# A change to a kernel

A Trainium2 kernel in raw Bass. Each change is traced through the code before it is run; then its result is given, and at the end why.

## The inputs

From the reference program:

~~~python
kernel_name = 'mk_gnn_preln_d1_gnn_r8_5e6148'
~~~

The reference program's inputs, by name, type and shape:

~~~text
x: float32 [12500, 32]
src: int32 [400000]
dst: int32 [400000]
edge_attr_16: float32 [400000, 16]
edge_type_8: int32 [400000]
node_type_4: int32 [12500]
L0_gnn_hetero_w: float32 [4, 32, 32]
L0_gnn_hetero_b: float32 [4, 32]
L0_gnn_edge_type_emb: float32 [8, 16]
L0_gnn_edge_attr_w: float32 [16, 16]
L0_gnn_att_w: float32 [96, 1]
L0_gnn_lin_w: float32 [48, 32]
~~~

## The kernel

This version passes the check below. Parts that the changes do not touch are left out, as marked.

~~~python
import concourse.bass as bass
from concourse import mybir
from contextlib import ExitStack
N_NODES = 12500
N_EDGES = 400000
F_IN = 32
F_EDGE = 16
N_NODE_TYPES = 4
N_EDGE_TYPES = 8
SLOPE = 0.2
P = 128
EPP = N_EDGES // P
NPP = -(-N_NODES // P)
N_PAD = P * NPP
T = 25
CHUNKS = EPP // T
U = 5
ITERS = CHUNKS // U
G = 5
TG = T // G
YW = F_IN + 2
VW = F_IN + 1
RW = F_IN + 3
META = 3 * T + 1
BIG = 3.0e38
ROUND = 12582912.0
N7 = 7
NODE_ITERS = NPP // N7
MB = N7 * N_NODE_TYPES
SRCH = 4
S_PAD = SRCH * ITERS
BLK = 625
NBLK = N_EDGES // BLK
def gnn_kernel(nc, x, meta, dst_rows, dst_blocks, dst_tmajor, dst_last_of_block, row_edges, row_last, edge_attr_t, node_type,
               hetero_wT, hetero_bT, edge_type_emb, edge_attr_w, att_w, lin_w, out):
    fp32, bf16, i32 = mybir.dt.float32, mybir.dt.bfloat16, mybir.dt.int32
    ALU, ACT, AX = mybir.AluOpType, mybir.ActivationFunctionType, mybir.AxisListType
    ds = bass.ds
    table_dram = nc.dram_tensor("table_dram", (N_PAD, YW), fp32, kind="Internal").ap()
    dst_hi_dram = nc.dram_tensor("dst_hi_dram", (CHUNKS, T * P), bf16, kind="Internal").ap()
    rows_dram = nc.dram_tensor("rows_dram", (N_EDGES, RW), fp32, kind="Internal").ap()
    rows_pm = rows_dram.rearrange("(p e) f -> p e f", p=P)
    ctx = ExitStack()
    with ctx:
        def sb(name, shape, dt=fp32):
            return ctx.enter_context(nc.sbuf_tensor(name, shape, dt))
        def sem(name):
            return ctx.enter_context(nc.semaphore(name))
        ident = sb("ident", [P, P])
        part = sb("part", [P, 1])
        free98 = sb("free98", [P, NPP])
        free128 = sb("free128", [P, P])
        node_id = sb("node_id", [P, S_PAD])
# ... lines 54 to 74 left out
        last_rows = node_buf[:].rearrange("p (n f) -> p n f", f=RW)
# ... lines 76 to 85 left out
        dst_f = sb("dst_f", [P, EPP])
        hi_f = sb("hi_f", [P, EPP])
# ... lines 88 to 119 left out
        cnt = sb("cnt", [P, NPP])
# ... lines 121 to 123 left out
        pos = sb("pos", [P, NPP], i32)
        redge_i = sb("redge_i", [P, 4], i32)
        redge = sb("redge", [P, 4])
# ... lines 127 to 129 left out
        head_idx = sb("head_idx", [P, 2], i32)
        own = sb("own", [P, RW])
        tails = sb("tails", [P, RW])
        contrib = sb("contrib", [P, P])
        mtail = sb("mtail", [P, P])
        wtail = sb("wtail", [P, P])
        wtailT = sb("wtailT", [P, P])
        fix = sb("fix", [P, 4])
        joined = sb("joined", [P, RW])
        scale = sb("scale", [P, 2, NPP])
        def bank(name, n=1):
            return ctx.enter_context(nc.psum_tensor(name, [P, n, 512], fp32))
        ps_attr = bank("ps_attr", 2)
        ps_msg = bank("ps_msg", 2)
        ps_pick = bank("ps_pick", 2)
        ps_misc = bank("ps_misc", 2)
        ps_hmT = [ps_attr, ps_pick]
# ... lines 147 to 168 left out
        table_out = sem("table_out")
# ... lines 170 to 172 left out
        gather_turns = sem("gather_turns")
# ... lines 174 to 194 left out
        head_idx_ready = sem("head_idx_ready")
        own_in = sem("own_in")
        tails_in = sem("tails_in")
        mtail_mm = sem("mtail_mm")
        targs_ready = sem("targs_ready")
        texp_done = sem("texp_done")
        wtailT_mm = sem("wtailT_mm")
        wtailT_sb = sem("wtailT_sb")
        tsum_mm = sem("tsum_mm")
        joined_ready = sem("joined_ready")
        joined_out = sem("joined_out")
        last_in = sem("last_in")
        out_ready = sem("out_ready")
        out_done = sem("out_done")
        def count(n):
            return n + 1
        def start_at_one(eng, *sems):
            for s in sems:
                eng.sem_inc(s, 1)
        block = ctx.enter_context(nc.Block())
        @block.sync
        def _(sp):
            def load_hib(c, u):
                sp.dma_start(hib_sb[u][:], dst_hi_dram[ds(c, 1), :].rearrange("a e -> (a e)")
                             .partition_broadcast(P)).then_inc(hib_in[u], 16)
            def load_attr(c, u):
                sp.dma_start(attr_sb[u][:], edge_attr_t[:, ds(c, 1), :].rearrange("k a m -> k (a m)")).then_inc(
                    attr_in[u], 16)
            sp.dma_start(x_sb[:], x).then_inc(x_in, 16)
            sp.dma_start(ntype[:], node_type).then_inc(x_in, 16)
            for dst, src in ((scores_w[:, 0:F_IN], lin_w[0:F_IN, :]),
                             (scores_w[:, F_IN:F_IN + 1], att_w[F_IN:2 * F_IN, :]),
                             (scores_w[:, F_IN + 1:F_IN + 2], att_w[0:F_IN, :]),
                             (het_wT[:], hetero_wT), (het_bT[:], hetero_bT),
                             (emb[:], edge_type_emb.partition_broadcast(P)),
                             (att_type[:], att_w[2 * F_IN:2 * F_IN + F_EDGE, 0].partition_broadcast(P)),
                             (blk_last[:], dst_last_of_block.partition_broadcast(P)),
                             (redge_i[:], row_edges), (rlast_i[:], row_last.partition_broadcast(P))):
                sp.dma_start(dst, src).then_inc(weights_in, 16)
            sp.dma_start(dst_i, dst_tmajor).then_inc(dst_in, 16)
            for u in range(U):
                sp.dma_start(meta_sb[u][:], meta[:, u, :]).then_inc(meta_in[u], 16)
            sp.wait_ge(zeroed, 2)
            for g in range(G):
                k = slice(g * F_EDGE, (g + 1) * F_EDGE)
                sp.dma_start(attr_w[k, k], edge_attr_w).then_inc(diag_in, 16)
                sp.dma_start(msg_w[k, g * VW:g * VW + F_IN], lin_w[F_IN:F_IN + F_EDGE, :]).then_inc(diag_in, 16)
                sp.dma_start(msg_w[k, g * VW + F_IN:(g + 1) * VW],
                             att_w[2 * F_IN + F_EDGE:2 * F_IN + 2 * F_EDGE, :]).then_inc(diag_in, 16)
            for u in range(U):
                load_attr(u, u)
            sp.wait_ge(tab_sb, NODE_ITERS + 2)
            sp.dma_start(table_dram.rearrange("(p n) f -> p n f", p=P), table).then_inc(table_out, 16)
            sp.wait_ge(hi_ready, 1)
            sp.dma_start(dst_hi_dram.rearrange("c (a b) -> (c a b)", a=1).rearrange("(p e) -> p e", p=P),
                         hi_b).then_inc(hi_out, 16)
            sp.dma_start(dst_i, dst_rows).then_inc(dst_in, 16)
            sp.wait_ge(hi_out, 16)
            for u in range(U):
                load_hib(u, u)
            with sp.Fori(1, ITERS) as i:
                for u in range(U):
                    sp.wait_ge(sums_ready, count(i * U + u + 1 - U))
                    sp.dma_start(meta_sb[u][:], meta[:, ds(i * U + u, 1), :].rearrange("p a m -> p (a m)")).then_inc(
                        meta_in[u], 16)
                    load_hib(i * U + u, u)
                    load_attr(i * U + u, u)
            for u in range(U):
                sp.wait_ge(stored[u], 16 * ITERS)
            sp.dma_start(tails[:], rows_pm[:, EPP - 1, :]).then_inc(tails_in, 16)
            sp.wait_ge(out_ready, 1)
            sp.dma_start(out, h[:]).then_inc(out_done, 16)
            sp.wait_ge(out_done, 16)
            sp.wait_ge(table_out, 16)
        @block.gpsimd
        def _(pool):
            nc.gpsimd.memset(attr_w[:], 0.0).then_inc(zeroed, 1)
            nc.gpsimd.memset(msg_w[:], 0.0).then_inc(zeroed, 1)
            nc.gpsimd.memset(ident[:], 0.0).then_inc(consts, 1)
            pool.wait_ge(consts, 1)
            nc.gpsimd.affine_select(out=ident[:], in_=ident[:], compare_op=ALU.not_equal, fill=1.0, base=0,
                                    pattern=[[-1, P]], channel_multiplier=1).then_inc(consts, 1)
            for tile, base, step, mult in ((part, 0, 0, 1), (free98, 0, 1, 0), (free128, 0, 1, 0),
                                           (node_id, 0, 1, NPP), (types8, 0, 1, 0),
                                           (group_row, 0, -N_NODE_TYPES, 1)):
                nc.gpsimd.iota(tile[:], [[step, tile.shape[1]]], base=base, channel_multiplier=mult,
                               allow_small_or_imprecise_dtypes=True).then_inc(consts, 1)
            pool.wait_ge(table_out, 16)
            with pool.Fori(0, ITERS) as i:
                for u in range(U):
                    pool.wait_ge(meta_in[u], (i + 1) * 16)
                    pool.sem_inc(gather_turns, 1)
                    for t in range(T):
                        nc.gpsimd.indirect_dma_start(
                            gath[u][:, t, :], None, table_dram,
                            bass.IndirectOffsetOnAxis(ap=meta_sb[u][:, t:t + 1], axis=0)).then_inc(gathered[u], 16)
                    if u < SRCH:
                        pool.wait_ge(blk_idx_ready, i * SRCH + u + 1)
                        pool.sem_inc(gather_turns, 1)
                        nc.gpsimd.indirect_dma_start(
                            blk[u], None, dst_blocks,
                            bass.IndirectOffsetOnAxis(ap=blk_idx[u][:], axis=0)).then_inc(blk_in[u], 16)
            pool.wait_ge(head_idx_ready, 1)
            for u in range(U):
                pool.wait_ge(stored[u], 16 * ITERS)
            nc.gpsimd.indirect_dma_start(own[:], None, rows_dram,
                                         bass.IndirectOffsetOnAxis(ap=head_idx[:, 0:1], axis=0)).then_inc(own_in, 16)
            pool.wait_ge(joined_ready, 1)
            nc.gpsimd.indirect_dma_start(rows_dram, bass.IndirectOffsetOnAxis(ap=head_idx[:, 1:2], axis=0),
                                         joined[:], None, bounds_check=N_EDGES - 1, oob_is_err=False).then_inc(
                joined_out, 16)
            pool.wait_ge(joined_out, 16)
            for n in range(NPP):
                nc.gpsimd.indirect_dma_start(
                    last_rows[:, n, :], None, rows_dram,
                    bass.IndirectOffsetOnAxis(ap=pos[:, n:n + 1], axis=0)).then_inc(last_in, 16)
        @block.scalar
        def _(act):
            start_at_one(act, hmT_sb, rows_sums)
            act.wait_ge(node_w_mm, 1)
            nc.scalar.copy(node_w[:], ps_misc[:, 0, 0:YW])
            nc.scalar.copy(node_b[:], ps_misc[0:MB, 0, YW:2 * YW]).then_inc(node_w_sb, 1)
            act.wait_ge(var_ready, 1)
            nc.scalar.sqrt(stat[:, 3, :], stat[:, 2, :]).then_inc(dev_ready, 1)
            with act.Fori(0, NODE_ITERS // 2) as i:
                for k in range(2):
                    n = i * 2 + k
                    act.wait_ge(hmT_mm, n + 1)
                    act.wait_ge(tab_mm, n + 1)
                    for b, w in enumerate((4 * P, 3 * P)):
                        last = nc.scalar.copy(hmT[k][:, b * 4 * P:b * 4 * P + w], ps_hmT[k][:, b, 0:w])
                    last.then_inc(hmT_sb, 1)
            act.wait_ge(half_ready, 1)
            act.wait_ge(head_counted, 1)
            act.wait_ge(weights_in, 10 * 16)
            with act.Fori(0, ITERS) as i:
                for u in range(U):
                    c = i * U + u
                    if u < SRCH:
                        k = i * SRCH + u
                        nc.scalar.activation(sign[:, 0:NBLK - 1], blk_last[:, 0:NBLK - 1], ACT.Sign,
                                             bias=node_half[:, ds(k, 1)], scale=-1.0,
                                             accum_out=sign_sum[u][:]).then_inc(act_step, 1)
                        act.wait_ge(act_step, k + 1)
                        nc.scalar.activation(blk_idx[u][:], sign_sum[u][:], ACT.Copy, bias=(NBLK - 1) / 2,
                                             scale=0.5).then_inc(blk_idx_ready, 1)
                        nc.scalar.copy(blk_sign[:, ds(k, 1)], sign_sum[u][:])
                    act.wait_ge(attr_mm, c + 1)
                    act.wait_ge(eae_ready, count(c))
                    nc.scalar.mul(eae_s[:], ps_attr[0:G * F_EDGE, :, 0:TG * P // 2], SLOPE).then_inc(eae_scaled, 1)
                    act.wait_ge(args_ready, c + 1)
                    nc.scalar.activation(wts[:], args[:], ACT.Exp).then_inc(exp_done, 1)
                    nc.scalar.copy(rows[u][:, :, VW], mrun[:, 1:T + 1])
                    nc.scalar.copy(rows[u][:, :, VW + 1], dstc[:, 1:T + 1])
                    act.wait_ge(exp_done, c + 1)
                    act.wait_ge(sums_ready, count(c))
                    nc.scalar.copy(keep[:, :, 1:T + 1], wts[:, 1:2, :].broadcast_to([P, VW, T])).then_inc(
                        keep_ready, 1)
                    act.wait_ge(sums_ready, count(c + 1))
                    nc.scalar.copy(rows[u][:, :, 0:VW], sums[:, :, 1:T + 1].rearrange("p f t -> p t f")).then_inc(
                        rows_sums, 1)
                    act.wait_ge(rows_sums, count(c + 1))
                    act.dma_start(rows_pm[:, ds(c * T, T), :], rows[u][:]).then_inc(stored[u], 16)
                for u in range(SRCH):
                    act.wait_ge(blk_in[u], (i + 1) * 16)
                    act.sem_inc(act_turns, 1)
                    last = nc.scalar.activation(blk_trash[u], blk[u], ACT.Sign,
                                                bias=node_half[:, ds(i * SRCH + u, 1)], scale=-1.0,
                                                accum_out=in_sign[:, ds(i * SRCH + u, 1)])
                last.then_inc(in_counted, 1)
                for u in range(U):
                    act.wait_ge(stored[u], (i + 1) * 16)
            act.wait_ge(targs_ready, 1)
            nc.scalar.activation(wtail[:], mtail[:], ACT.Exp)
            nc.scalar.activation(fix[:, 2:3], fix[:, 1:2], ACT.Exp).then_inc(texp_done, 1)
        @block.tensor
        def _(pe):
            pe.sem_inc(tab_mm, 2)
            start_at_one(pe, pick_mm, msg_mm)
            pe.wait_ge(weights_in, 10 * 16)
            nc.tensor.matmul(ps_misc[:, 0, 0:YW], het_wT[:], scores_w[:], start=True, stop=True)
            pe.wait_ge(node_b7_ready, 1)
            nc.tensor.matmul(ps_misc[0:MB, 0, YW:2 * YW], het_bT7[:].rearrange("f a b -> f (a b)"), scores_w[:],
                             start=True, stop=True).then_inc(node_w_mm, 1)
            pe.wait_ge(consts, 2)
            pe.wait_ge(node_w_sb, 1)
            pe.wait_ge(node_b7_ready, 2)
            def transposes(n, k):
                pe.wait_ge(hm_ready, n + 1)
                if not isinstance(n, int) or n:
                    pe.wait_ge(hmT_sb, n)
                    pe.wait_ge(maskT_sb, n)
                nc.tensor.transpose(ps_msg[0:MB, k, 0:P], hmask[k][:], ident[:])
                for j in range(N7):
                    last = nc.tensor.transpose(ps_hmT[k][:, j // 4, j % 4 * P:(j % 4 + 1) * P], hm[k][:, j, :],
                                               ident[:])
                last.then_inc(hmT_mm, 1)
            def products(n, k):
                pe.wait_ge(hmT_sb, count(n + 1))
                pe.wait_ge(maskT_sb, count(n + 1))
                pe.wait_ge(tab_sb, n + 1)
                nc.tensor.matmul(ps_misc[:, k, 0:N7 * YW], maskT[k][:], node_b7[:].rearrange("p a b -> p (a b)"),
                                 start=True, stop=False)
                for j in range(N7):
                    last = nc.tensor.matmul(ps_misc[:, k, j * YW:(j + 1) * YW], hmT[k][:, j * P:(j + 1) * P],
                                            node_w[:], start=False, stop=(j == N7 - 1))
                last.then_inc(tab_mm, 1)
# ... lines 402 to 404 left out
                products(i * 2, 0)
                transposes(i * 2 + 2, 0)
                products(i * 2 + 1, 1)
            transposes(NODE_ITERS - 1, 1)
            products(NODE_ITERS - 2, 0)
            products(NODE_ITERS - 1, 1)
            pe.wait_ge(s_parts, 1)
            pe.wait_ge(diag_in, 3 * G * 16)
            with pe.Fori(0, ITERS) as i:
                for u in range(U):
                    c = i * U + u
                    pe.wait_ge(attr_in[u], (i + 1) * 16)
                    pe.wait_ge(eae_ready, count(c))
                    for b in range(2):
                        last = nc.tensor.matmul(ps_attr[0:G * F_EDGE, b, 0:TG * P // 2], attr_w[:],
                                                attr_sb[u][:, b * (TG * P // 2):(b + 1) * (TG * P // 2)],
                                                start=True, stop=True)
                    last.then_inc(attr_mm, 1)
                    pe.wait_ge(onehot_ready, c + 1)
                    for g in range(TG):
                        pe.wait_ge(picked, count((c * TG + (g - 1 if g else 0)) * G))
                        for j in range(G):
                            t = g * G + j
# ... lines 428 to 431 left out
                        last.then_inc(pick_mm, 1)
                    pe.wait_ge(eae_ready, count(c + 1))
                    pe.wait_ge(msg_added, count(c))
                    eae_flat = eae[:].rearrange("k a b -> k (a b)")
                    for g in range(TG):
                        last = nc.tensor.matmul(ps_msg[:, g // 3, g % 3 * G * VW:(g % 3 + 1) * G * VW],
                                                eae_flat[:, g * P:(g + 1) * P], msg_w[:], start=True, stop=True)
                    last.then_inc(msg_mm, 1)
            pe.wait_ge(tails_in, 16)
            pe.wait_ge(head_idx_ready, 1)
            nc.tensor.transpose(ps_misc[:, 0, 0:P], mtail[:], ident[:]).then_inc(mtail_mm, 1)
            pe.wait_ge(texp_done, 1)
            nc.tensor.transpose(ps_misc[:, 0, P:2 * P], wtail[:], ident[:]).then_inc(wtailT_mm, 1)
            pe.wait_ge(wtailT_sb, 1)
            nc.tensor.matmul(ps_misc[:, 0, 2 * P:2 * P + VW], wtailT[:], tails[:, 0:VW], start=True,
                             stop=True).then_inc(tsum_mm, 1)
        @block.vector
        def _(dve):
            v = nc.vector
            dve.sem_inc(tab_sb, 2)
            start_at_one(dve, maskT_sb, eae_ready, picked, msg_added, sums_ready)
            steps = [0]
            def done(ins, at=0):
                steps[0] += 1
                ins.then_inc(dve_step, 1)
                dve.wait_ge(dve_step, at + steps[0])
            v.memset(keep[:, :, 0:1], 0.0)
            v.memset(sums[:], 0.0)
            done(v.memset(mrun[:], 0.0))
            dve.wait_ge(weights_in, 10 * 16)
            v.tensor_copy(het_bT7[:], het_bT[:].unsqueeze(1).broadcast_to([F_IN, N7, N_NODE_TYPES])).then_inc(
                node_b7_ready, 1)
            dve.wait_ge(x_in, 32)
# ... lines 465 to 469 left out
            done(v.tensor_reduce(stat[:, 0, :], sq, AX.X, ALU.add))
            v.tensor_scalar(stat[:, 2, :], stat[:, 0, :], 1.0 / F_IN, 1e-5, ALU.mult, ALU.add).then_inc(var_ready, 1)
            done(v.tensor_copy(ntype_f[:], ntype[:]))
            dve.wait_ge(consts, 8)
# ... lines 474 to 486 left out
            def by_type(n, k):
                v.tensor_tensor(hm[k][:].rearrange("p n (k f) -> p n k f", f=F_IN),
                                h[:, ds(n * N7, N7), :].unsqueeze(2).broadcast_to([P, N7, N_NODE_TYPES, F_IN]),
                                tmask[:, ds(n * N7, N7), :].unsqueeze(3).broadcast_to([P, N7, N_NODE_TYPES, F_IN]),
                                ALU.mult)
                v.tensor_copy(hmask[k][:].rearrange("p (n k) -> p n k", k=N_NODE_TYPES),
                              tmask[:, ds(n * N7, N7), :]).then_inc(hm_ready, 1)
            def from_psum(n, k):
                dve.wait_ge(hmT_mm, n + 1)
                dve.wait_ge(tab_mm, n + 1)
                v.tensor_copy(maskT[k][:], ps_msg[0:MB, k, 0:P]).then_inc(maskT_sb, 1)
            def table_rows(n, k):
                dve.wait_ge(tab_mm, n + 3)
                v.tensor_scalar(table[:, ds(n * N7, N7), :],
                                ps_misc[:, k, 0:N7 * YW].rearrange("p (n f) -> p n f", f=YW), 1.0, None,
                                ALU.mult).then_inc(tab_sb, 1)
# ... lines 503 to 521 left out
            v.tensor_copy(s_dst[:, 2, :], s_rest[:]).then_inc(s_parts, 1)
            def div98(to, src, at=0):
                done(v.tensor_scalar(to, src, 1.0 / NPP, 0.5 / NPP - 0.5, ALU.mult, ALU.add), at)
                done(v.tensor_scalar(to, to, ROUND, ROUND, ALU.add, ALU.subtract), at)
            dve.wait_ge(dst_in, 16)
            done(v.tensor_copy(dst_f[:], dst_i))
            div98(hi_f[:], dst_f[:])
            v.tensor_copy(hi_b, hi_f[:]).then_inc(hi_ready, 1)
            done(v.scalar_tensor_tensor(emb_act[:], emb[:], SLOPE, emb[:], ALU.mult, ALU.max))
            done(v.tensor_tensor(emb_act[:], emb_act[:], att_type[:].unsqueeze(1).broadcast_to(
                [P, N_EDGE_TYPES, F_EDGE]), ALU.mult))
            done(v.tensor_reduce(type_score[:], emb_act[:], AX.X, ALU.add))
            v.tensor_scalar(node_half[:], node_id[:], 0.5, None, ALU.add).then_inc(half_ready, 1)
            done(v.tensor_copy(redge[:], redge_i[:]))
            done(v.tensor_copy(rlast[:], rlast_i[:]))
            dve.wait_ge(dst_in, 32)
            done(v.tensor_copy(dst_f[:], dst_i))
            v.tensor_scalar(dst_f[:], dst_f[:], redge[:, 0:1], 0.0, ALU.is_equal, ALU.add,
                            accum_out=head[:, 0:1]).then_inc(head_counted, 1)
            dve.wait_ge(head_counted, 1)
            done(v.scalar_tensor_tensor(head[:, 1:2], part[:], float(EPP), head[:, 0:1], ALU.mult, ALU.add))
            done(v.tensor_scalar(head[:, 1:2], head[:, 1:2], -1.0, None, ALU.add))
            done(v.tensor_tensor(head[:, 2:3], redge[:, 0:1], redge[:, 2:3], ALU.is_equal))
            done(v.tensor_tensor(head[:, 3:4], redge[:, 1:2], redge[:, 3:4], ALU.is_equal))
            done(v.scalar_tensor_tensor(head[:, 3:4], head[:, 0:1], float(EPP), head[:, 3:4], ALU.is_equal, ALU.mult))
            done(v.scalar_tensor_tensor(head[:, 4:5], head[:, 3:4], 0.0, head[:, 2:3], ALU.is_equal, ALU.mult))
            done(v.tensor_scalar(head[:, 5:6], head[:, 4:5], -float(2 ** 21), float(2 ** 21), ALU.mult, ALU.add))
            done(v.tensor_tensor(head[:, 5:6], head[:, 5:6], head[:, 1:2], ALU.add))
            done(v.tensor_copy(head_idx[:, 0:1], head[:, 1:2]))
            done(v.tensor_copy(head_idx[:, 1:2], head[:, 5:6]))
            done(v.tensor_scalar(contrib[:], free128[:], part[:, 0:1], None, ALU.is_lt))
            done(v.scalar_tensor_tensor(contrib[:], rlast[:], redge[:, 0:1], contrib[:], ALU.is_equal, ALU.mult))
            before = steps[0]
            STEPS = 18
            with dve.Fori(0, ITERS) as i:
                for u in range(U):
                    c = i * U + u
                    at = i * (U * STEPS)
                    m = meta_sb[u]
                    dve.wait_ge(hib_in[u], (i + 1) * 16)
                    dve.wait_ge(pick_mm, count(c * TG))
                    v.tensor_scalar(onehot[:], hib_sb[u][:], part[:, 0:1], None, ALU.is_equal).then_inc(
                        onehot_ready, 1)
                    dve.wait_ge(eae_scaled, c + 1)
                    dve.wait_ge(msg_mm, count(c))
                    v.tensor_tensor(eae[:], eae_s[:], ps_attr[0:G * F_EDGE, :, 0:TG * P // 2], ALU.max).then_inc(
                        eae_ready, 1)
                    dve.wait_ge(meta_in[u], (i + 1) * 16)
# ... lines 570 to 602 left out
                    done(v.tensor_tensor(args[:, 1, :], mrun[:, 0:T], pen[:], ALU.add), at)
                    v.tensor_tensor(args[:, 1, :], args[:, 1, :], mrun[:, 1:T + 1], ALU.subtract).then_inc(
                        args_ready, 1)
                    done(v.tensor_copy(terms[:, :, 0:1], sums[:, :, T:T + 1]), at)
# ... lines 607 to 612 left out
                    v.tensor_tensor_scan(sums[:].rearrange("p f t -> p (f t)"), keep[:].rearrange("p f t -> p (f t)"),
                                         terms[:].rearrange("p f t -> p (f t)"), 0.0, ALU.mult,
                                         ALU.add).then_inc(sums_ready, 1)
                    dve.wait_ge(sums_ready, count(c + 1))
            assert steps[0] == before + U * STEPS
            steps[0] = before + U * STEPS * ITERS
            dve.wait_ge(in_counted, ITERS)
            done(v.tensor_scalar(cnt[:], blk_sign[:, 0:NPP], 0.5, (NBLK - 1) / 2, ALU.mult, ALU.add))
            done(v.scalar_tensor_tensor(cnt[:], cnt[:], 2.0 * BLK, in_sign[:, 0:NPP], ALU.mult, ALU.add))
            done(v.tensor_scalar(cnt[:], cnt[:], 0.5, BLK / 2 - 1.0, ALU.mult, ALU.add))
            done(v.tensor_scalar(cnt[:], cnt[:], 0.0, None, ALU.max))
            done(v.tensor_copy(pos[:], cnt[:]))
            dve.wait_ge(tails_in, 16)
            v.tensor_copy(mtail[:], tails[:, VW:VW + 1].broadcast_to([P, P])).then_inc(head_idx_ready, 1)
            dve.wait_ge(mtail_mm, 1)
            done(v.tensor_tensor(mtail[:], ps_misc[:, 0, 0:P], contrib[:], ALU.mult))
            done(v.tensor_scalar(wtailT[:], contrib[:], BIG, BIG, ALU.mult, ALU.subtract))
            done(v.tensor_tensor(mtail[:], mtail[:], wtailT[:], ALU.add))
            done(v.tensor_reduce(fix[:, 0:1], mtail[:], AX.X, ALU.max))
            dve.wait_ge(own_in, 16)
            done(v.tensor_tensor(fix[:, 0:1], fix[:, 0:1], own[:, VW:VW + 1], ALU.max))
            done(v.tensor_tensor(fix[:, 1:2], own[:, VW:VW + 1], fix[:, 0:1], ALU.subtract))
            v.tensor_scalar(mtail[:], mtail[:], fix[:, 0:1], None, ALU.subtract).then_inc(targs_ready, 1)
            dve.wait_ge(wtailT_mm, 1)
            v.tensor_copy(wtailT[:], ps_misc[:, 0, P:2 * P]).then_inc(wtailT_sb, 1)
            v.tensor_copy(joined[:, VW:VW + 1], fix[:, 0:1])
            v.tensor_copy(joined[:, VW + 1:RW], own[:, VW + 1:RW])
            dve.wait_ge(tsum_mm, 1)
            v.scalar_tensor_tensor(joined[:, 0:VW], own[:, 0:VW], fix[:, 2:3], ps_misc[:, 0, 2 * P:2 * P + VW],
                                   ALU.mult, ALU.add).then_inc(joined_ready, 1)
            dve.wait_ge(last_in, 16 * NPP)
            done(v.tensor_tensor(scale[:, 0, :], last_rows[:, :, VW + 1], node_id[:, 0:NPP], ALU.is_equal))
            done(v.tensor_scalar(scale[:, 1, :], last_rows[:, :, F_IN], 1e-16, None, ALU.add))
            done(v.reciprocal(scale[:, 1, :], scale[:, 1, :]))
            done(v.tensor_tensor(scale[:, 0, :], scale[:, 0, :], scale[:, 1, :], ALU.mult))
            done(v.tensor_tensor(h[:], last_rows[:, :, 0:F_IN], scale[:, 0, :].unsqueeze(2).broadcast_to(
                [P, NPP, F_IN]), ALU.mult))
            v.tensor_tensor(h[:], h[:], x_sb[:], ALU.add).then_inc(out_ready, 1)
def kernel(x, src, dst, edge_attr_16, edge_type_8, node_type_4, L0_gnn_hetero_w, L0_gnn_hetero_b,
           L0_gnn_edge_type_emb, L0_gnn_edge_attr_w, L0_gnn_att_w, L0_gnn_lin_w):
    import numpy as np
    import concourse.bacc as bacc
    from concourse.bass_utils import run_bass_kernel_spmd
    x, src, dst = np.asarray(x), np.asarray(src), np.asarray(dst)
    node_type, edge_type = np.asarray(node_type_4), np.asarray(edge_type_8)
    pad = N_PAD - N_NODES
    rows = dst.reshape(P, EPP)
    before = np.full((P, 1), -1, dst.dtype)
    dst_prev = np.concatenate([before, rows], axis=1)
    windows = np.stack([dst_prev[:, c * T:(c + 1) * T + 1] for c in range(CHUNKS)], axis=1)
    meta = np.concatenate([src.reshape(P, CHUNKS, T), windows, edge_type.reshape(P, CHUNKS, T)], axis=2)
    none = np.full((1,), -1, dst.dtype)
    row_edges = np.stack([rows[:, 0], rows[:, -1], np.concatenate([none, rows[:-1, -1]]),
                          np.concatenate([rows[1:, 0], none])], axis=1)
    attr = np.asarray(edge_attr_16).reshape(P, CHUNKS, TG, G, F_EDGE).transpose(3, 4, 1, 2, 0)
    arrays = {
        "x_in": np.concatenate([x, np.zeros((pad, F_IN), x.dtype)]).reshape(P, NPP, F_IN),
        "meta_in": meta,
        "dst_rows_in": rows,
        "dst_blocks_in": dst.reshape(NBLK, BLK),
        "dst_tmajor_in": rows.T.reshape(P, EPP),
        "dst_last_of_block_in": dst[BLK - 1::BLK],
        "row_edges_in": row_edges,
        "row_last_in": rows[:, -1],
        "edge_attr_t_in": attr.reshape(G * F_EDGE, CHUNKS, TG * P),
        "node_type_in": np.concatenate([node_type, np.zeros((pad,), node_type.dtype)]).reshape(P, NPP),
        "hetero_wT_in": np.asarray(L0_gnn_hetero_w).transpose(2, 0, 1).reshape(F_IN, N_NODE_TYPES * F_IN),
        "hetero_bT_in": np.asarray(L0_gnn_hetero_b).T,
        "edge_type_emb_in": np.asarray(L0_gnn_edge_type_emb),
        "edge_attr_w_in": np.asarray(L0_gnn_edge_attr_w),
        "att_w_in": np.asarray(L0_gnn_att_w),
        "lin_w_in": np.asarray(L0_gnn_lin_w),
    }
    nc = bacc.Bacc("TRN2", target_bir_lowering=False, num_devices=1)
    args = []
    for name in list(arrays):
        arrays[name] = np.ascontiguousarray(arrays[name])
        args.append(nc.dram_tensor(name, arrays[name].shape, mybir.dt.from_np(arrays[name].dtype),
                                   kind="ExternalInput").ap())
    out = nc.dram_tensor("out_dram", (P, NPP, F_IN), mybir.dt.float32, kind="ExternalOutput").ap()
    gnn_kernel(nc, *args, out)
    result = run_bass_kernel_spmd(nc, [arrays], core_ids=[0])
    return result.results[0]["out_dram"].reshape(N_PAD, F_IN)[:N_NODES]
~~~

## The check

Each version is built for the chip and then run in the instruction-level simulator with its race detector on. The run must end, and the outputs must be finite and agree with the reference within bounds. A version can fail by a data race, a semaphore race, a deadlock, NaN or inf, wrong values, a read of memory that it has not written, or a refusal by the build. The simulator fills memory that was never written with NaN and refuses most reads of bytes that still belong to an earlier tile.

## Change 1, to the kernel above

~~~diff
--- before.py
+++ after.py
@@ -38,8 +38,10 @@
     ds = bass.ds
     table_dram = nc.dram_tensor("table_dram", (N_PAD, YW), fp32, kind="Internal").ap()
     dst_hi_dram = nc.dram_tensor("dst_hi_dram", (CHUNKS, T * P), bf16, kind="Internal").ap()
-    rows_dram = nc.dram_tensor("rows_dram", (N_EDGES, RW), fp32, kind="Internal").ap()
-    rows_pm = rows_dram.rearrange("(p e) f -> p e f", p=P)
+    rows_dram = nc.dram_tensor("rows_dram", (N_EDGES + N_PAD, RW), fp32, kind="Internal").ap()
+    rows_pm = rows_dram[0:N_EDGES, :].rearrange("(p e) f -> p e f", p=P)
+    rows_after = rows_dram[1:N_EDGES + 1, :].rearrange("(p e) f -> p e f", p=P)
+    node_rows = rows_dram[N_EDGES:N_EDGES + N_PAD, :].rearrange("(p n) f -> p n f", p=P)
     ctx = ExitStack()
     with ctx:
         def sb(name, shape, dt=fp32):
@@ -137,6 +139,14 @@
         fix = sb("fix", [P, 4])
         joined = sb("joined", [P, RW])
         scale = sb("scale", [P, 2, NPP])
+        falls = sb("falls", [P, 2])
+        unsorted = sb("unsorted", [P, 1])
+        unsorted_i = sb("unsorted_i", [P, 1], i32)
+        before_me = sb("before_me", [P, P])
+        tile_rows = sb("tile_rows", [P, RW])
+        next_row = sb("next_row", [P, 2])
+        mg = sb("mg", [P, 8])
+        merge_idx = sb("merge_idx", [P, 2], i32)
         def bank(name, n=1):
             return ctx.enter_context(nc.psum_tensor(name, [P, n, 512], fp32))
         ps_attr = bank("ps_attr", 2)
@@ -202,6 +212,28 @@
         wtailT_sb = sem("wtailT_sb")
         tsum_mm = sem("tsum_mm")
         joined_ready = sem("joined_ready")
+        falls_ready = sem("falls_ready")
+        falls_mm = sem("falls_mm")
+        unsorted_ready = sem("unsorted_ready")
+        pos_ready = sem("pos_ready")
+        join_step = sem("join_step")
+        merge_step = sem("merge_step")
+        last_step = sem("last_step")
+        node_rows_ready = sem("node_rows_ready")
+        node_rows_out = sem("node_rows_out")
+        sp_turns = sem("sp_turns")
+        tile_in = sem("tile_in")
+        merge_keys = sem("merge_keys")
+        merge_keys_mm = sem("merge_keys_mm")
+        merge_idx_ready = sem("merge_idx_ready")
+        node_in = sem("node_in")
+        merge_args = sem("merge_args")
+        merge_exp = sem("merge_exp")
+        merge_wT_mm = sem("merge_wT_mm")
+        merge_wT_sb = sem("merge_wT_sb")
+        merge_sum_mm = sem("merge_sum_mm")
+        merge_row_ready = sem("merge_row_ready")
+        merge_out = sem("merge_out")
         joined_out = sem("joined_out")
         last_in = sem("last_in")
         out_ready = sem("out_ready")
@@ -211,6 +243,9 @@
         def start_at_one(eng, *sems):
             for s in sems:
                 eng.sem_inc(s, 1)
+        def is_unsorted(eng):
+            eng.wait_ge(unsorted_ready, 1)
+            return eng.value_load(unsorted_i[0:1, 0:1], min_val=0, max_val=1)
         block = ctx.enter_context(nc.Block())
         @block.sync
         def _(sp):
@@ -252,6 +287,8 @@
             sp.wait_ge(hi_out, 16)
             for u in range(U):
                 load_hib(u, u)
+            sp.wait_ge(node_rows_ready, 1)
+            sp.dma_start(node_rows, last_rows).then_inc(node_rows_out, 16)
             with sp.Fori(1, ITERS) as i:
                 for u in range(U):
                     sp.wait_ge(sums_ready, count(i * U + u + 1 - U))
@@ -261,7 +298,18 @@
                     load_attr(i * U + u, u)
             for u in range(U):
                 sp.wait_ge(stored[u], 16 * ITERS)
-            sp.dma_start(tails[:], rows_pm[:, EPP - 1, :]).then_inc(tails_in, 16)
+            flag = is_unsorted(sp)
+            with sp.If(flag < 1):
+                sp.dma_start(tails[:], rows_pm[:, EPP - 1, :]).then_inc(tails_in, 16)
+                sp.wait_ge(tails_in, 16)
+            with sp.If(flag >= 1):
+                sp.wait_ge(node_rows_out, 16)
+                with sp.Fori(0, EPP) as t:
+                    sp.dma_start(tile_rows[:], rows_pm[:, ds(t, 1), :].rearrange("p a f -> p (a f)")).then_inc(
+                        tile_in, 16)
+                    sp.dma_start(next_row[:], rows_after[:, ds(t, 1), VW:RW].rearrange("p a f -> p (a f)")).then_inc(tile_in, 16)
+                    sp.wait_ge(merge_row_ready, t + 1)
+                    sp.sem_inc(sp_turns, 1)
             sp.wait_ge(out_ready, 1)
             sp.dma_start(out, h[:]).then_inc(out_done, 16)
             sp.wait_ge(out_done, 16)
@@ -294,16 +342,35 @@
                         nc.gpsimd.indirect_dma_start(
                             blk[u], None, dst_blocks,
                             bass.IndirectOffsetOnAxis(ap=blk_idx[u][:], axis=0)).then_inc(blk_in[u], 16)
-            pool.wait_ge(head_idx_ready, 1)
             for u in range(U):
                 pool.wait_ge(stored[u], 16 * ITERS)
-            nc.gpsimd.indirect_dma_start(own[:], None, rows_dram,
-                                         bass.IndirectOffsetOnAxis(ap=head_idx[:, 0:1], axis=0)).then_inc(own_in, 16)
-            pool.wait_ge(joined_ready, 1)
-            nc.gpsimd.indirect_dma_start(rows_dram, bass.IndirectOffsetOnAxis(ap=head_idx[:, 1:2], axis=0),
-                                         joined[:], None, bounds_check=N_EDGES - 1, oob_is_err=False).then_inc(
-                joined_out, 16)
-            pool.wait_ge(joined_out, 16)
+            flag = is_unsorted(pool)
+            with pool.If(flag < 1):
+                pool.wait_ge(head_idx_ready, 1)
+                nc.gpsimd.indirect_dma_start(own[:], None, rows_dram,
+                                             bass.IndirectOffsetOnAxis(ap=head_idx[:, 0:1], axis=0)).then_inc(own_in, 16)
+                pool.wait_ge(joined_ready, 1)
+                nc.gpsimd.indirect_dma_start(rows_dram, bass.IndirectOffsetOnAxis(ap=head_idx[:, 1:2], axis=0),
+                                             joined[:], None, bounds_check=N_EDGES - 1, oob_is_err=False).then_inc(
+                    joined_out, 16)
+                pool.wait_ge(joined_out, 16)
+            with pool.If(flag >= 1):
+                pool.wait_ge(node_rows_out, 16)
+                with pool.Fori(0, EPP) as t:
+                    pool.wait_ge(merge_idx_ready, t + 1)
+                    pool.sem_inc(gather_turns, 1)
+                    nc.gpsimd.indirect_dma_start(
+                        own[:], None, rows_dram,
+                        bass.IndirectOffsetOnAxis(ap=merge_idx[:, 0:1], axis=0)).then_inc(node_in, 16)
+                    pool.wait_ge(merge_row_ready, t + 1)
+                    pool.sem_inc(gather_turns, 1)
+                    nc.gpsimd.indirect_dma_start(
+                        rows_dram, bass.IndirectOffsetOnAxis(ap=merge_idx[:, 1:2], axis=0), joined[:], None,
+                        bounds_check=N_EDGES + N_PAD - 1, oob_is_err=False).then_inc(merge_out, 16)
+                    pool.wait_ge(merge_out, t * 16 + 16)
+                    pool.sem_inc(gather_turns, 1)
+            pool.wait_ge(pos_ready, 1)
+            pool.wait_ge(node_rows_out, 16)
             for n in range(NPP):
                 nc.gpsimd.indirect_dma_start(
                     last_rows[:, n, :], None, rows_dram,
@@ -364,9 +431,16 @@
                 last.then_inc(in_counted, 1)
                 for u in range(U):
                     act.wait_ge(stored[u], (i + 1) * 16)
-            act.wait_ge(targs_ready, 1)
-            nc.scalar.activation(wtail[:], mtail[:], ACT.Exp)
-            nc.scalar.activation(fix[:, 2:3], fix[:, 1:2], ACT.Exp).then_inc(texp_done, 1)
+            flag = is_unsorted(act)
+            with act.If(flag < 1):
+                act.wait_ge(targs_ready, 1)
+                nc.scalar.activation(wtail[:], mtail[:], ACT.Exp)
+                nc.scalar.activation(fix[:, 2:3], fix[:, 1:2], ACT.Exp).then_inc(texp_done, 1)
+            with act.If(flag >= 1):
+                with act.Fori(0, EPP) as t:
+                    act.wait_ge(merge_args, t + 1)
+                    nc.scalar.activation(wtail[:], mtail[:], ACT.Exp)
+                    nc.scalar.activation(fix[:, 2:3], fix[:, 1:2], ACT.Exp).then_inc(merge_exp, 1)
         @block.tensor
         def _(pe):
             pe.sem_inc(tab_mm, 2)
@@ -408,6 +482,9 @@
             transposes(NODE_ITERS - 1, 1)
             products(NODE_ITERS - 2, 0)
             products(NODE_ITERS - 1, 1)
+            pe.wait_ge(falls_ready, 1)
+            nc.tensor.matmul(ps_misc[:, 0, 0:1], before_me[:], falls[:, 0:1], start=True, stop=True).then_inc(
+                falls_mm, 1)
             pe.wait_ge(s_parts, 1)
             pe.wait_ge(diag_in, 3 * G * 16)
             with pe.Fori(0, ITERS) as i:
@@ -437,14 +514,26 @@
                         last = nc.tensor.matmul(ps_msg[:, g // 3, g % 3 * G * VW:(g % 3 + 1) * G * VW],
                                                 eae_flat[:, g * P:(g + 1) * P], msg_w[:], start=True, stop=True)
                     last.then_inc(msg_mm, 1)
-            pe.wait_ge(tails_in, 16)
-            pe.wait_ge(head_idx_ready, 1)
-            nc.tensor.transpose(ps_misc[:, 0, 0:P], mtail[:], ident[:]).then_inc(mtail_mm, 1)
-            pe.wait_ge(texp_done, 1)
-            nc.tensor.transpose(ps_misc[:, 0, P:2 * P], wtail[:], ident[:]).then_inc(wtailT_mm, 1)
-            pe.wait_ge(wtailT_sb, 1)
-            nc.tensor.matmul(ps_misc[:, 0, 2 * P:2 * P + VW], wtailT[:], tails[:, 0:VW], start=True,
-                             stop=True).then_inc(tsum_mm, 1)
+            flag = is_unsorted(pe)
+            with pe.If(flag < 1):
+                pe.wait_ge(tails_in, 16)
+                pe.wait_ge(head_idx_ready, 1)
+                nc.tensor.transpose(ps_misc[:, 0, 0:P], mtail[:], ident[:]).then_inc(mtail_mm, 1)
+                pe.wait_ge(texp_done, 1)
+                nc.tensor.transpose(ps_misc[:, 0, P:2 * P], wtail[:], ident[:]).then_inc(wtailT_mm, 1)
+                pe.wait_ge(wtailT_sb, 1)
+                nc.tensor.matmul(ps_misc[:, 0, 2 * P:2 * P + VW], wtailT[:], tails[:, 0:VW], start=True,
+                                 stop=True).then_inc(tsum_mm, 1)
+            with pe.If(flag >= 1):
+                with pe.Fori(0, EPP) as t:
+                    pe.wait_ge(merge_keys, t + 1)
+                    nc.tensor.transpose(ps_misc[:, 0, 0:P], mtail[:], ident[:])
+                    nc.tensor.transpose(ps_misc[:, 0, P:2 * P], contrib[:], ident[:]).then_inc(merge_keys_mm, 1)
+                    pe.wait_ge(merge_exp, t + 1)
+                    nc.tensor.transpose(ps_misc[:, 1, 0:P], wtail[:], ident[:]).then_inc(merge_wT_mm, 1)
+                    pe.wait_ge(merge_wT_sb, t + 1)
+                    nc.tensor.matmul(ps_misc[:, 1, 2 * P:2 * P + VW], wtailT[:], tile_rows[:, 0:VW], start=True,
+                                     stop=True).then_inc(merge_sum_mm, 1)
         @block.vector
         def _(dve):
             v = nc.vector
@@ -455,6 +544,13 @@
                 steps[0] += 1
                 ins.then_inc(dve_step, 1)
                 dve.wait_ge(dve_step, at + steps[0])
+            def stage(own_steps):
+                taken = [0]
+                def stage_done(ins, at=0):
+                    taken[0] += 1
+                    ins.then_inc(own_steps, 1)
+                    dve.wait_ge(own_steps, at + taken[0])
+                return stage_done
             v.memset(keep[:, :, 0:1], 0.0)
             v.memset(sums[:], 0.0)
             done(v.memset(mrun[:], 0.0))
@@ -536,6 +632,14 @@
             done(v.tensor_copy(rlast[:], rlast_i[:]))
             dve.wait_ge(dst_in, 32)
             done(v.tensor_copy(dst_f[:], dst_i))
+            v.memset(before_me[:], 1.0)
+            done(v.scalar_tensor_tensor(hi_f[:, 0:EPP - 1], dst_f[:, 0:EPP - 1], 1.0, dst_f[:, 1:EPP], ALU.mult,
+                                        ALU.is_gt, accum_out=falls[:, 0:1]))
+            done(v.tensor_tensor(falls[:, 1:2], redge[:, 2:3], redge[:, 0:1], ALU.is_gt))
+            v.tensor_tensor(falls[:, 0:1], falls[:, 0:1], falls[:, 1:2], ALU.add).then_inc(falls_ready, 1)
+            dve.wait_ge(falls_mm, 1)
+            done(v.tensor_scalar(unsorted[:], ps_misc[:, 0, 0:1], 1.0, None, ALU.min))
+            v.tensor_copy(unsorted_i[:], unsorted[:]).then_inc(unsorted_ready, 1)
             v.tensor_scalar(dst_f[:], dst_f[:], redge[:, 0:1], 0.0, ALU.is_equal, ALU.add,
                             accum_out=head[:, 0:1]).then_inc(head_counted, 1)
             dve.wait_ge(head_counted, 1)
@@ -551,6 +655,10 @@
             done(v.tensor_copy(head_idx[:, 1:2], head[:, 5:6]))
             done(v.tensor_scalar(contrib[:], free128[:], part[:, 0:1], None, ALU.is_lt))
             done(v.scalar_tensor_tensor(contrib[:], rlast[:], redge[:, 0:1], contrib[:], ALU.is_equal, ALU.mult))
+            dve.wait_ge(table_out, 16)
+            v.memset(last_rows[:, :, 0:VW], 0.0)
+            v.memset(last_rows[:, :, VW:VW + 1], -BIG)
+            v.memset(last_rows[:, :, VW + 1:RW], -1.0).then_inc(node_rows_ready, 1)
             before = steps[0]
             STEPS = 18
             with dve.Fori(0, ITERS) as i:
@@ -621,31 +729,83 @@
             done(v.scalar_tensor_tensor(cnt[:], cnt[:], 2.0 * BLK, in_sign[:, 0:NPP], ALU.mult, ALU.add))
             done(v.tensor_scalar(cnt[:], cnt[:], 0.5, BLK / 2 - 1.0, ALU.mult, ALU.add))
             done(v.tensor_scalar(cnt[:], cnt[:], 0.0, None, ALU.max))
-            done(v.tensor_copy(pos[:], cnt[:]))
-            dve.wait_ge(tails_in, 16)
-            v.tensor_copy(mtail[:], tails[:, VW:VW + 1].broadcast_to([P, P])).then_inc(head_idx_ready, 1)
-            dve.wait_ge(mtail_mm, 1)
-            done(v.tensor_tensor(mtail[:], ps_misc[:, 0, 0:P], contrib[:], ALU.mult))
-            done(v.tensor_scalar(wtailT[:], contrib[:], BIG, BIG, ALU.mult, ALU.subtract))
-            done(v.tensor_tensor(mtail[:], mtail[:], wtailT[:], ALU.add))
-            done(v.tensor_reduce(fix[:, 0:1], mtail[:], AX.X, ALU.max))
-            dve.wait_ge(own_in, 16)
-            done(v.tensor_tensor(fix[:, 0:1], fix[:, 0:1], own[:, VW:VW + 1], ALU.max))
-            done(v.tensor_tensor(fix[:, 1:2], own[:, VW:VW + 1], fix[:, 0:1], ALU.subtract))
-            v.tensor_scalar(mtail[:], mtail[:], fix[:, 0:1], None, ALU.subtract).then_inc(targs_ready, 1)
-            dve.wait_ge(wtailT_mm, 1)
-            v.tensor_copy(wtailT[:], ps_misc[:, 0, P:2 * P]).then_inc(wtailT_sb, 1)
-            v.tensor_copy(joined[:, VW:VW + 1], fix[:, 0:1])
-            v.tensor_copy(joined[:, VW + 1:RW], own[:, VW + 1:RW])
-            dve.wait_ge(tsum_mm, 1)
-            v.scalar_tensor_tensor(joined[:, 0:VW], own[:, 0:VW], fix[:, 2:3], ps_misc[:, 0, 2 * P:2 * P + VW],
-                                   ALU.mult, ALU.add).then_inc(joined_ready, 1)
+            done(v.tensor_scalar(scale[:, 0, :], node_id[:, 0:NPP], float(N_EDGES), None, ALU.add))
+            done(v.tensor_tensor(scale[:, 0, :], scale[:, 0, :], cnt[:], ALU.subtract))
+            done(v.scalar_tensor_tensor(cnt[:], scale[:, 0, :], unsorted[:, 0:1], cnt[:], ALU.mult, ALU.add))
+            v.tensor_copy(pos[:], cnt[:]).then_inc(pos_ready, 1)
+            flag = is_unsorted(dve)
+            with dve.If(flag < 1):
+                joined_step = stage(join_step)
+                dve.wait_ge(tails_in, 16)
+                v.tensor_copy(mtail[:], tails[:, VW:VW + 1].broadcast_to([P, P])).then_inc(head_idx_ready, 1)
+                dve.wait_ge(mtail_mm, 1)
+                joined_step(v.tensor_tensor(mtail[:], ps_misc[:, 0, 0:P], contrib[:], ALU.mult))
+                joined_step(v.tensor_scalar(wtailT[:], contrib[:], BIG, BIG, ALU.mult, ALU.subtract))
+                joined_step(v.tensor_tensor(mtail[:], mtail[:], wtailT[:], ALU.add))
+                joined_step(v.tensor_reduce(fix[:, 0:1], mtail[:], AX.X, ALU.max))
+                dve.wait_ge(own_in, 16)
+                joined_step(v.tensor_tensor(fix[:, 0:1], fix[:, 0:1], own[:, VW:VW + 1], ALU.max))
+                joined_step(v.tensor_tensor(fix[:, 1:2], own[:, VW:VW + 1], fix[:, 0:1], ALU.subtract))
+                v.tensor_scalar(mtail[:], mtail[:], fix[:, 0:1], None, ALU.subtract).then_inc(targs_ready, 1)
+                dve.wait_ge(wtailT_mm, 1)
+                v.tensor_copy(wtailT[:], ps_misc[:, 0, P:2 * P]).then_inc(wtailT_sb, 1)
+                v.tensor_copy(joined[:, VW:VW + 1], fix[:, 0:1])
+                v.tensor_copy(joined[:, VW + 1:RW], own[:, VW + 1:RW])
+                dve.wait_ge(tsum_mm, 1)
+                v.scalar_tensor_tensor(joined[:, 0:VW], own[:, 0:VW], fix[:, 2:3], ps_misc[:, 0, 2 * P:2 * P + VW],
+                                       ALU.mult, ALU.add).then_inc(joined_ready, 1)
+            with dve.If(flag >= 1):
+                merged_step = stage(merge_step)
+                merged_step(v.tensor_scalar(before_me[:], free128[:], part[:, 0:1], None, ALU.is_gt))
+                merged_step(v.memset(mg[:], 0.0))
+                STEPS = 14
+                with dve.Fori(0, EPP) as t:
+                    at = t * STEPS
+                    dve.wait_ge(tile_in, t * 32 + 32)
+                    merged_step(v.tensor_scalar(mg[:, 0:1], mg[:, 0:1], 1.0, None, ALU.add), at)
+                    merged_step(v.tensor_scalar(mg[:, 1:2], mg[:, 0:1], float(EPP), None, ALU.is_equal), at)
+                    merged_step(v.tensor_tensor(mg[:, 2:3], tile_rows[:, VW + 1:RW], next_row[:, 1:2], ALU.not_equal), at)
+                    merged_step(v.tensor_tensor(mg[:, 1:2], mg[:, 1:2], mg[:, 2:3], ALU.max), at)
+                    merged_step(v.tensor_scalar(mg[:, 3:4], tile_rows[:, VW + 1:RW], part[:, 0:1], 1.0, ALU.add,
+                                                ALU.add), at)
+                    merged_step(v.scalar_tensor_tensor(mg[:, 3:4], mg[:, 3:4], mg[:, 1:2], part[:], ALU.mult,
+                                                       ALU.subtract), at)
+                    merged_step(v.tensor_scalar(mg[:, 3:4], mg[:, 3:4], -1.0, None, ALU.add), at)
+                    v.tensor_copy(mtail[:], mg[:, 3:4].broadcast_to([P, P]))
+                    v.tensor_copy(contrib[:], tile_rows[:, VW:VW + 1].broadcast_to([P, P])).then_inc(merge_keys, 1)
+                    v.tensor_scalar(merge_idx[:, 0:1], tile_rows[:, VW + 1:RW], float(N_EDGES), None,
+                                    ALU.add).then_inc(merge_idx_ready, 1)
+                    dve.wait_ge(merge_keys_mm, t + 1)
+                    merged_step(v.tensor_scalar(wtailT[:], ps_misc[:, 0, 0:P], mg[:, 3:4], None, ALU.is_equal), at)
+                    merged_step(v.tensor_tensor(mtail[:], wtailT[:], ps_misc[:, 0, P:2 * P], ALU.mult), at)
+                    v.tensor_tensor(contrib[:], wtailT[:], before_me[:], ALU.mult)
+                    merged_step(v.tensor_scalar(wtailT[:], wtailT[:], BIG, BIG, ALU.mult, ALU.subtract), at)
+                    v.tensor_tensor(mtail[:], mtail[:], wtailT[:], ALU.add)
+                    merged_step(v.tensor_reduce(mg[:, 5:6], contrib[:], AX.X, ALU.add), at)
+                    v.scalar_tensor_tensor(mg[:, 5:6], mg[:, 5:6], 0.0, mg[:, 1:2], ALU.is_equal, ALU.mult)
+                    merged_step(v.tensor_reduce(fix[:, 0:1], mtail[:], AX.X, ALU.max), at)
+                    merged_step(v.tensor_scalar(mg[:, 5:6], mg[:, 5:6], -float(2 ** 21), float(2 ** 21) + N_EDGES,
+                                                ALU.mult, ALU.add), at)
+                    dve.wait_ge(node_in, t * 16 + 16)
+                    v.tensor_tensor(merge_idx[:, 1:2], mg[:, 5:6], tile_rows[:, VW + 1:RW], ALU.add)
+                    merged_step(v.tensor_tensor(fix[:, 0:1], fix[:, 0:1], own[:, VW:VW + 1], ALU.max), at)
+                    v.tensor_tensor(fix[:, 1:2], own[:, VW:VW + 1], fix[:, 0:1], ALU.subtract)
+                    v.tensor_scalar(mtail[:], mtail[:], fix[:, 0:1], None, ALU.subtract).then_inc(merge_args, 1)
+                    dve.wait_ge(merge_wT_mm, t + 1)
+                    v.tensor_copy(wtailT[:], ps_misc[:, 1, 0:P]).then_inc(merge_wT_sb, 1)
+                    v.tensor_copy(joined[:, VW:VW + 1], fix[:, 0:1])
+                    v.tensor_copy(joined[:, VW + 1:RW], tile_rows[:, VW + 1:RW])
+                    dve.wait_ge(merge_sum_mm, t + 1)
+                    v.scalar_tensor_tensor(joined[:, 0:VW], own[:, 0:VW], fix[:, 2:3],
+                                           ps_misc[:, 1, 2 * P:2 * P + VW], ALU.mult,
+                                           ALU.add).then_inc(merge_row_ready, 1)
+            finished = stage(last_step)
             dve.wait_ge(last_in, 16 * NPP)
-            done(v.tensor_tensor(scale[:, 0, :], last_rows[:, :, VW + 1], node_id[:, 0:NPP], ALU.is_equal))
-            done(v.tensor_scalar(scale[:, 1, :], last_rows[:, :, F_IN], 1e-16, None, ALU.add))
-            done(v.reciprocal(scale[:, 1, :], scale[:, 1, :]))
-            done(v.tensor_tensor(scale[:, 0, :], scale[:, 0, :], scale[:, 1, :], ALU.mult))
-            done(v.tensor_tensor(h[:], last_rows[:, :, 0:F_IN], scale[:, 0, :].unsqueeze(2).broadcast_to(
+            finished(v.tensor_tensor(scale[:, 0, :], last_rows[:, :, VW + 1], node_id[:, 0:NPP], ALU.is_equal))
+            finished(v.tensor_scalar(scale[:, 1, :], last_rows[:, :, F_IN], 1e-16, None, ALU.add))
+            finished(v.reciprocal(scale[:, 1, :], scale[:, 1, :]))
+            finished(v.tensor_tensor(scale[:, 0, :], scale[:, 0, :], scale[:, 1, :], ALU.mult))
+            finished(v.tensor_tensor(h[:], last_rows[:, :, 0:F_IN], scale[:, 0, :].unsqueeze(2).broadcast_to(
                 [P, NPP, F_IN]), ALU.mult))
             v.tensor_tensor(h[:], h[:], x_sb[:], ALU.add).then_inc(out_ready, 1)
 def kernel(x, src, dst, edge_attr_16, edge_type_8, node_type_4, L0_gnn_hetero_w, L0_gnn_hetero_b,
~~~

### Trace

1. Hunks in order.
   - `rows_dram` grows to `N_EDGES + N_PAD` = 412544 rows. `rows_pm` covers rows 0..399999, `rows_after` rows 1..400000, and `node_rows` rows 400000..412543.
   - Eight small SBUF tensors are added, with no new PSUM.
   - 22 semaphores and the helper `is_unsorted` are added.
   - SP adds a DMA of `last_rows` to `node_rows`, and its tail read moves under a branch.
   - Pool: `own` and `joined` move under a branch. `pos_ready` and `node_rows_out` are waited for before the last gathers.
   - ACT: the tail exponentials are branched.
   - PE: one new matmul into `ps_misc[:, 0, 0:1]`, and the tail is branched.
   - DVE: the count of falls, the flag, memsets of `last_rows`, the `cnt` blend, two tail branches and the `finished` steps.

2. Which branch runs? The unchanged version finds node ends by a search over block ends (`blk_last`, `blk_idx`), which needs ascending `dst`, and it passes. The drawn `dst` is therefore ascending. Then `falls[:, 0:1]` counts `dst_f[:, 0:3124] * 1.0 > dst_f[:, 1:3125]`, which is 0 in each row. `falls[:, 1:2]` tests `redge[:, 2:3] > redge[:, 0:1]`, the previous row's last against this row's first; partition 0 has -1. Both are zero, so the flag is 0 and only `flag < 1` executes. The other branch must still build.

3. The falls instructions. `hi_f` as scratch: an earlier reader is `tensor_copy(hi_b, hi_f[:])` on the same DVE queue, followed by many completed `done` waits. `dst_f` was written by a `done` copy after `dst_in` reached 32. Both inputs start at partition 0, so the quadrant hazard does not arise. The accumulator output is followed by `done` before `falls` is added. `head_counted`, which ACT needs, comes after the last use of both buffers.

4. Could the handshake deadlock? DVE waits `falls_mm` after raising `falls_ready`. PE reaches `pe.wait_ge(falls_ready, 1)` after `products(13, 1)`. These need `hmT_sb`, `maskT_sb` and `tab_sb`, all raised by ACT and by DVE code before this point. `s_parts` is raised before this point too. There is no cycle.

5. Bank 0 of `ps_misc`: its last earlier reader is `table_rows(12, 0)`. DVE is strict FIFO, and several `done` waits lie between it and `falls_ready`, so the PE write comes after that read. DVE reads after `falls_mm`. The next PE write to the bank is the tail transpose, behind `head_idx_ready`. No bank is touched by two engines at once. `before_me` is all ones, memset ahead of a `done`, so each of the 128 outputs is the full sum. `start=True` makes it an overwrite.

6. The flag itself: `unsorted` is guarded by `done`, and `unsorted_i` is int32 with `unsorted_ready` on its write. Every engine runs `eng.wait_ge(unsorted_ready, 1)` before `value_load`, DVE included. Nothing rewrites it. The Trainium skill does not say anything against a register load on a given engine.

7. `last_rows` memsets. `node_buf` holds `last_rows`; the guard `dve.wait_ge(table_out, 16)` suggests `table` lives there too, and its DMA has then landed. Do columns add up? 0:33, 33:34 and 34:35 cover RW = 35. The third memset carries `node_rows_ready`, and DVE is FIFO. SP waits for it, then reads. Do the main loop's buffers alias `node_buf`? Lines 54 to 74 and 76 to 85 are left out, and `blk[u]` is a view of something. ACT's `head_counted` wait ahead of the searches points to the `dst` buffers rather than `node_buf`, but this is not shown. The final gathers overwrite `last_rows` only after `pool.wait_ge(node_rows_out, 16)`.

8. Is the DRAM write to `node_rows` unordered with `own` and `joined`? In the sorted branch Pool does not wait `node_rows_out` before them. The bytes decide it. `head_idx[:, 0:1]` is 3125*p + count - 1, below 400000. `head_idx[:, 1:2]` is that or above 2^21, dropped by `bounds_check=N_EDGES - 1`. Rows 400000 and up are never touched, so the actual accesses are disjoint. Only a detector that charged an indirect access with the whole tensor would object. The ACT stores into `rows_pm` are disjoint as well.

9. Removed waits. Pool formerly knew `pos` was ready through `head_idx_ready`; it now has `pos_ready`, incremented on the copy itself. `head_idx` remains covered inside the branch. `stored` waits stay ahead of the branch on SP and Pool. SP's tails DMA feeds `tails_in`, which PE and DVE still await.

10. Values: `cnt` = (node_id + 400000 - cnt) * 0 + cnt = cnt, exactly, with every step under `done`. `scale` is rewritten later, after `last_in`. So `pos` is unchanged.

11. Step counters. New `done` calls before the loop are included in `before`; the loop still has 18 per `u`, so the assert holds. `join_step` counts 1 to 6, awaited in order; `last_step` counts 1 to 5. Separate semaphores keep the branches from disturbing `dve_step`.

12. The unexecuted branch, for building. `merged_step` occurs 14 times per trip: seven before the keys, then equal, mult, BIG, reduce, reduce, scale, max. With two before the loop, trip t waits 14t + 3 upward, which fits. PSUM operands are one per DVE instruction; PE output ranges end at 256 + 33 columns, within 512. Is `rows_after[:, ds(t, 1), VW:RW].rearrange("p a f -> p (a f)")` mergeable? The `a` dim has count 1 but stride 35, against 2 elements in `f`; other such merges in the code are contiguous. A count of 1 makes any stride meaningless, so a merge is sound, though the builder's rule is not printed.

13. SP's wait for `node_rows_ready` before its loop: DVE raises it before its own main loop, needing only `table_out`, `falls_mm` and loads already issued. No stall. Added SBUF is roughly 750 bytes per partition; the total cannot be formed.

14. Weighing: no certain fault on the executed path. The remaining doubts are a build refusal of the strided singleton merge, a hidden alias of `node_buf`, and a coarse view of the indirect accesses. The riskiest new access is the `node_rows` DMA from `last_rows`, closed by `pool.wait_ge(node_rows_out, 16)` ahead of the last gathers. The forecast is that it passes.

Verdict before the run: it passes the check (chance of passing: 73 in 100).

### Result

The version passed the check.

## Why change 1 passed

A near version was refused by the build:

~~~text
ValueError: Your last dimension for rows_dram ap.ap=[[109375, 128]] isn't contiguous! This results in O(n) DMAs for 1 element each. Fix or silence with `dma_start(..., allow_slow_non_contiguous=True)` or `with nc.allow_non_contiguous_dma(reason=...)`, which add [1, 1] padding
  line 850, in kernel: gnn_kernel(nc, *args, out)
  line 249, in gnn_kernel: @block.sync
  line 309, in _: sp.dma_start(next_dst[:], rows_after[:, ds(t, 1), VW + 1]).then_inc(tile_in, 16)
~~~

From that version to this one (the hunks that bear on the fault; 6 others are left out):

~~~diff
--- before.py
+++ after.py
@@ -145,5 +145,5 @@
         before_me = sb("before_me", [P, P])
         tile_rows = sb("tile_rows", [P, RW])
-        next_dst = sb("next_dst", [P, 1])
+        next_row = sb("next_row", [P, 2])
         mg = sb("mg", [P, 8])
         merge_idx = sb("merge_idx", [P, 2], i32)
@@ -301,12 +304,11 @@
                 sp.wait_ge(tails_in, 16)
             with sp.If(flag >= 1):
-                sp.wait_ge(node_rows_ready, 1)
-                sp.dma_start(node_rows, last_rows).then_inc(node_rows_out, 16)
                 sp.wait_ge(node_rows_out, 16)
                 with sp.Fori(0, EPP) as t:
                     sp.dma_start(tile_rows[:], rows_pm[:, ds(t, 1), :].rearrange("p a f -> p (a f)")).then_inc(
                         tile_in, 16)
-                    sp.dma_start(next_dst[:], rows_after[:, ds(t, 1), VW + 1]).then_inc(tile_in, 16)
+                    sp.dma_start(next_row[:], rows_after[:, ds(t, 1), VW:RW].rearrange("p a f -> p (a f)")).then_inc(tile_in, 16)
                     sp.wait_ge(merge_row_ready, t + 1)
+                    sp.sem_inc(sp_turns, 1)
             sp.wait_ge(out_ready, 1)
             sp.dma_start(out, h[:]).then_inc(out_done, 16)
@@ -761,9 +765,8 @@
                     merged_step(v.tensor_scalar(mg[:, 0:1], mg[:, 0:1], 1.0, None, ALU.add), at)
                     merged_step(v.tensor_scalar(mg[:, 1:2], mg[:, 0:1], float(EPP), None, ALU.is_equal), at)
-                    merged_step(v.tensor_tensor(mg[:, 2:3], tile_rows[:, VW + 1:RW], next_dst[:], ALU.not_equal), at)
+                    merged_step(v.tensor_tensor(mg[:, 2:3], tile_rows[:, VW + 1:RW], next_row[:, 1:2], ALU.not_equal), at)
                     merged_step(v.tensor_tensor(mg[:, 1:2], mg[:, 1:2], mg[:, 2:3], ALU.max), at)
-                    merged_step(v.scalar_tensor_tensor(mg[:, 3:4], tile_rows[:, VW + 1:RW], part[:, 0:1],
-                                                       mg[:, 4:5], ALU.add, ALU.add), at)
-                    merged_step(v.tensor_scalar(mg[:, 3:4], mg[:, 3:4], 1.0, None, ALU.add), at)
+                    merged_step(v.tensor_scalar(mg[:, 3:4], tile_rows[:, VW + 1:RW], part[:, 0:1], 1.0, ALU.add,
+                                                ALU.add), at)
                     merged_step(v.scalar_tensor_tensor(mg[:, 3:4], mg[:, 3:4], mg[:, 1:2], part[:], ALU.mult,
                                                        ALU.subtract), at)
~~~

The easiest place to break is the SP read in the `flag >= 1` branch. Likely the draw is ascending and the branch is skipped, but the build still traces it: the near version was refused on a line of that branch.

There, `rows_after[:, ds(t, 1), VW + 1]` used an integer index, which drops the feature dimension. The message prints what is left, `[[109375, 128]]`: 109375 = 3125 * 35, the step between partitions, with no contiguous last dimension. The message states the rule: a last dimension that is not contiguous means 1-element DMAs and is refused unless silenced. The Trainium skill's DMA page agrees on the cost: a strided last dimension lowers to one descriptor per element.

This version reads `rows_after[:, ds(t, 1), VW:RW].rearrange("p a f -> p (a f)")`. VW = 33 and RW = 35, so the last dimension is two adjacent floats. `next_row` is `[P, 2]` to match, and the comparison takes `next_row[:, 1:2]`, the same column VW + 1 as before.

On the executed path `node_rows` lies at rows 400000 and up, `bounds_check=N_EDGES - 1` keeps the `joined` scatter below it, and `pool.wait_ge(node_rows_out, 16)` holds back the gathers that overwrite `last_rows`. If the draw is ascending, as step 2 infers, the merge with a flag of 1 is not run.

On a chip. No chip run of this version is shown, and a pass in the simulator leaves that open.

The trace in hindsight. Step 12 met the deciding access, yet asked only whether the singleton merge is sound and left the builder's rule open. It did not say that the two-element slice is what supplies a contiguous last dimension. The recounts hold: 22 semaphores, eight tensors, 14 merge steps, 6 `join_step` and 5 `last_step` steps.

The pass settles three doubts for this check: the merge with stride 35 builds, no alias of `node_buf` does harm in this run, and the indirect accesses were not reported against the `node_rows` write. Steps 5 and 7 leaned on left-out lines, and step 7's remark on `head_counted` was a guess. Step 2's ascending `dst` was inferred from the earlier pass.

To carry over. When a change adds a DMA of one column from a wider DRAM row, even in a branch the test does not take, check that the sliced pattern keeps a contiguous last dimension: an integer index leaves only the strided one.
